# A change to a kernel

A Trainium2 kernel in raw Bass. Each change is traced through the code before it is run; then its result is given, and at the end why.

## The reference

~~~python
import numpy as np
import jax
import jax.numpy as jnp
def _softmax(x, axis=-1):
    return jax.nn.softmax(x, axis=axis)
def _gelu(x):
    return jax.nn.gelu(x, approximate=True)
def _silu(x):
    return jax.nn.silu(x)
def _sigmoid(x):
    return jax.nn.sigmoid(x)
def _layernorm(x, axis=-1, eps=1e-05):
    m = jnp.mean(x, axis=axis, keepdims=True)
    v = jnp.var(x, axis=axis, keepdims=True)
    return (x - m) / jnp.sqrt(v + eps)
def _scatter_add(tgt, idx, src, axis=0):
    return tgt.at[idx].add(src)
def _segment_sum(src, seg, n):
    return jax.ops.segment_sum(src, seg, n)
kernel_name = 'mk_adj_ffn_d1_adj_r2_2e9622'
def setup_inputs(seed: int=0):
    np.random.seed(seed)
    _w = jnp.asarray
    def _rec_inputs():
        import jax
        import jax.numpy as jnp
        _gk = jax.random.key(seed)
        x = -0.0005207 + 1.001 * jax.random.normal(jax.random.fold_in(_gk, 1), (64, 128, 128), jnp.float32)
        _w = (1.0 + jnp.arange(128, dtype=jnp.float32)) ** (-0.5)
        _w = _w / _w.mean()
        _pij = jnp.clip(0.0625 * _w[:, None] * _w[None, :], 0.0, 1.0)
        _a = jax.random.uniform(jax.random.fold_in(_gk, 2), (64, 128, 128)) < _pij
        adj = _a.astype(jnp.int32)
        return (x, adj)
    x, adj = _rec_inputs()
    def _L0_gnn_setup():
        import jax, jax.numpy as jnp
        import numpy as np
        ALPHA = 0.2
        NEG_INF = -9000000000000000.0
        key = jax.random.key(seed)
        k_h, k_adj, k_W, k_a = jax.random.split(key, 4)
        B, N, Din, Dout = (8, 512, 128, 128)
        h = jax.random.normal(k_h, (B, N, Din), dtype=jnp.float32)
        adj = jax.random.randint(k_adj, (B, N, N), 0, 2, dtype=jnp.int32)
        W = jax.random.normal(k_W, (Dout, Din), dtype=jnp.float32) * (1.0 / np.sqrt(Din))
        lim = np.float32(1.414 * np.sqrt(6.0 / (2 * Dout + 1)))
        a = jax.random.uniform(k_a, (2 * Dout, 1), dtype=jnp.float32, minval=-lim, maxval=lim)
        return {'h': h, 'adj': adj, 'W': W, 'a': a}
    _L0_gnn_all = _L0_gnn_setup()
    _L0_gnn_in = {k: v for k, v in _L0_gnn_all.items() if k in ('W', 'a')}
    del _L0_gnn_all
    def _L0_ffn_setup():
        import jax, jax.numpy as jnp
        import numpy as np
        D_MODEL = 128
        N_EXPERTS = 16
        HIDDEN = 256
        SCALE = 0.02
        key = jax.random.key(seed)
        ks = jax.random.split(key, 5)
        x = jax.random.normal(ks[0], (4, 4096, D_MODEL), dtype=jnp.float32)
        gate_w = jax.random.normal(ks[1], (D_MODEL, N_EXPERTS), dtype=jnp.float32) * SCALE
        gate_b = jnp.zeros((N_EXPERTS,), dtype=jnp.float32)
        w1 = jax.random.normal(ks[2], (N_EXPERTS, D_MODEL, HIDDEN), dtype=jnp.float32) * SCALE
        w2 = jax.random.normal(ks[3], (N_EXPERTS, D_MODEL, HIDDEN), dtype=jnp.float32) * SCALE
        w3 = jax.random.normal(ks[4], (N_EXPERTS, HIDDEN, D_MODEL), dtype=jnp.float32) * SCALE
        return {'x': x, 'gate_w': gate_w, 'gate_b': gate_b, 'w1': w1, 'w2': w2, 'w3': w3}
    _L0_ffn_all = _L0_ffn_setup()
    _L0_ffn_in = {k: v for k, v in _L0_ffn_all.items() if k in ('gate_w', 'gate_b', 'w1', 'w2', 'w3')}
    del _L0_ffn_all
    return {'x': x, 'adj': adj, 'L0_gnn_W': _L0_gnn_in['W'], 'L0_gnn_a': _L0_gnn_in['a'], 'L0_ffn_gate_w': _L0_ffn_in['gate_w'], 'L0_ffn_gate_b': _L0_ffn_in['gate_b'], 'L0_ffn_w1': _L0_ffn_in['w1'], 'L0_ffn_w2': _L0_ffn_in['w2'], 'L0_ffn_w3': _L0_ffn_in['w3']}
def reference(x, adj, L0_gnn_W, L0_gnn_a, L0_ffn_gate_w, L0_ffn_gate_b, L0_ffn_w1, L0_ffn_w2, L0_ffn_w3):
    import jax
    import jax.numpy as jnp
    def _L0_gnn_ref(h, adj, W, a):
        import jax, jax.numpy as jnp
        import numpy as np
        ALPHA = 0.2
        NEG_INF = -9000000000000000.0
        Wh = jnp.einsum('bnd,fd->bnf', h, W)
        F_ = Wh.shape[-1]
        a1 = a[:F_, 0]
        a2 = a[F_:, 0]
        src = Wh @ a1
        dst = Wh @ a2
        e = src[:, :, None] + dst[:, None, :]
        e = jnp.where(e > 0, e, ALPHA * e)
        e = jnp.where(adj > 0, e, NEG_INF)
        attention = jax.nn.softmax(e, axis=-1)
        h_prime = jnp.einsum('bij,bjf->bif', attention, Wh)
        return h_prime
    def _L0_ffn_ref(x, gate_w, gate_b, w1, w2, w3):
        import jax, jax.numpy as jnp
        import numpy as np
        D_MODEL = 128
        N_EXPERTS = 16
        HIDDEN = 256
        SCALE = 0.02
        n_experts = w1.shape[0]
        logits = jnp.einsum('bsd,de->bse', x, gate_w) + gate_b
        probs = jax.nn.softmax(logits, axis=-1)
        top_probs, top_idx = jax.lax.top_k(probs, 2)
        top_probs = top_probs / jnp.sum(top_probs, axis=-1, keepdims=True)
        dispatch = jnp.sum(jax.nn.one_hot(top_idx, n_experts, dtype=x.dtype) * top_probs[..., None], axis=-2)
        h1 = jnp.einsum('bsd,edh->bseh', x, w1)
        h2 = jnp.einsum('bsd,edh->bseh', x, w2)
        hidden = jax.nn.silu(h1) * h2
        expert_out = jnp.einsum('bseh,eho->bseo', hidden, w3)
        return jnp.einsum('bseo,bse->bso', expert_out, dispatch)
    x = x + _L0_gnn_ref(_layernorm(x, axis=-1), adj, L0_gnn_W, L0_gnn_a)
    x = x + _L0_ffn_ref(_layernorm(x, axis=-1), L0_ffn_gate_w, L0_ffn_gate_b, L0_ffn_w1, L0_ffn_w2, L0_ffn_w3)
    return x
_drawn_inputs = setup_inputs
def setup_inputs(seed=0):
    import zlib
    import numpy as np
    out = dict(_drawn_inputs(seed))
    spreads = {'L0_ffn_gate_b': (0.0, 0.8)}
    factors = {'L0_ffn_gate_w': 8.0, 'L0_ffn_w1': 8.0, 'L0_ffn_w2': 8.0, 'L0_ffn_w3': 8.0}
    for name, (base, spread) in spreads.items():
        noise = np.random.default_rng([zlib.crc32(name.encode()), seed]).standard_normal(out[name].shape)
        drawn = base * np.exp(spread * noise) if base else spread * noise
        out[name] = jnp.asarray(drawn.astype(out[name].dtype))
    for name, factor in factors.items():
        out[name] = (out[name] * factor).astype(out[name].dtype)
    return out
~~~

## The kernel

This version passes the check below. Parts that the changes do not touch are left out, as marked.

~~~python
import concourse.bass as bass
from concourse import mybir
from contextlib import ExitStack
F32 = mybir.dt.float32
BF16 = mybir.dt.bfloat16
I32 = mybir.dt.int32
U32 = mybir.dt.uint32
ALU = mybir.AluOpType
ACT = mybir.ActivationFunctionType
AX = mybir.AxisListType
def gat_moe_kernel(nc: bass.Bass, x, adj, gnn_w, gnn_a, gate_w, gate_b, w1, w2, w3, out):
    NG, N, D = x.shape
    P = 128
    assert N == P and D == P
    GG = 4
    NI = NG // GG
    NE = gate_w.shape[1]
    HID = w1.shape[2]
    HC = HID // P
    SLOPE, EPS = 0.2, 1e-5
    MASKED = 9e15 / SLOPE
    NSEG = 2
    TS = NG // NSEG
    IS = NI // NSEG
    QT = 4
    NT = -(-(2 * TS + NE - 1) // QT) * QT
    QS = NT // QT
    NQ = NSEG * QS
    ZC = NT // IS
    assert ZC * IS == NT
    DW = D + 1
    YB = 8
    CG = TS // QT
    CB = NQ - 3 * CG // 2
    assert CB % 2 == 0 and CB < NQ - YB
    xs = [nc.dram_tensor(f"sorted_rows{s}", (NT * P, DW), F32, kind="Internal").ap() for s in range(NSEG)]
    ys = [nc.dram_tensor(f"token_rows{s}", ((NT + 2 * TS) * P, D), F32, kind="Internal").ap() for s in range(NSEG)]
    ctx = ExitStack()
    with ctx:
        def sb(name, shape, dt=F32):
            return ctx.enter_context(nc.sbuf_tensor(name, shape, dt))
        def sem(name):
            return ctx.enter_context(nc.semaphore(name))
        X = sb("X", [P, NG, D])
        H2 = sb("H2", [P, NG, DW])
        DEST = sb("DEST", [P, NQ * QT], U32)
        W12 = sb("W12", [P, NE * 2 * HID])
        W3 = sb("W3", [P, NE * HC * D])
        LG = sb("LG", [P, NG, NE])
        GATE = sb("GATE", [P, 2, NG])
        ROW = sb("ROW", [P, NSEG, 2, TS], U32)
        EID = sb("EID", [1, NSEG * NT], I32)
        ident = sb("ident", [P, P])
        before = sb("before", [P, P])
# ... lines 55 to 57 left out
        e_rank = sb("e_rank", [P, NE])
        tile_no = sb("tile_no", [1, NT])
        half_neg = sb("half_neg", [P, GG])
        zeros = sb("zeros", [P, ZC, DW])
        Wg = sb("Wg", [P, D])
        a12 = sb("a12", [P, 2])
        a12b = sb("a12b", [P, 2, P])
        WgT = sb("WgT", [P, P])
        src_w = sb("src_w", [P, P])
        dst_w = sb("dst_w", [P, P])
        gw = sb("gw", [P, NE])
        gb = sb("gb", [P, NE])
        shared = sb("shared", [P, YB, GG * N])
        mask, lr, Wh = shared[:, 0:2, :], shared[:, 2:4, :], shared[:, 4:6, :]
        adj_t = shared[:, 6:8, :].bitcast(I32)
        stats = sb("stats", [P, 2, 2 * GG, 6])
# ... lines 74 to 87 left out
        TE = TS * NE
# ... lines 89 to 101 left out
        r_row = sb("r_row", [P, 2, TS])
        r_idf = sb("r_idf", [1, NT])
        r_id = sb("r_id", [1, NT, NE - 1])
        xs_t = sb("xs_t", [P, 2, QT, DW])
        xT = sb("xT", [P, 2, QT * P])
        sil = em[:].rearrange("p (k m) -> p k m", m=HC * P)
        w_t = sb("w_t", [P, QT, 2 * HID])
        hidT = prob[:].rearrange("p a (k m) -> p (a k) m", m=HC * P)
        yo = shared
        got = [b.rearrange("p a (k c d) -> p (a k) c d", c=2, d=D)
               for b in (hT[:], h2[:], shared[:, 0:2, :], shared[:, 2:4, :])]
        res, part = ([b.rearrange("p (k d) -> p k d", d=D) for b in bs]
                     for bs in ((h[:, 0, :], h[:, 1, :], shared[:, 4, :], shared[:, 5, :]),
                                (probT[:], h2T[:], shared[:, 6, :], shared[:, 7, :])))
        bank = [ctx.enter_context(nc.psum_tensor(f"bank{i}", [P, 512], F32)) for i in range(8)]
        loaded = [sem(f"loaded{i}") for i in range(2)]
        small_in = sem("small_in")
        weights_in = sem("weights_in")
        zeroed = [sem(f"zeroed{s}") for s in range(NSEG)]
        consts = sem("consts")
        const_steps = sem("const_steps")
        setup_v = sem("setup_v")
        setup_p = sem("setup_p")
# ... lines 125 to 140 left out
        scattered = [sem(f"scattered{s}") for s in range(NSEG)]
        xs_in, xs_turned, xT_ready = sem("xs_in"), sem("xs_turned"), sem("xT_ready")
        up_done, silu_ready, hid_ready = sem("up_done"), sem("silu_ready"), sem("hid_ready")
        down_done = sem("down_done")
        w_in = [sem(f"w_in{k}") for k in range(QT)]
        yo_ready, dest_ready, dest_steps = sem("yo_ready"), sem("dest_ready"), sem("dest_steps")
        y_sent = [sem(f"y_sent{i}") for i in range(YB)]
        y_in = [sem(f"y_in{i}") for i in range(4)]
        part_ready, res_ready = sem("part_ready"), sem("res_ready")
        out_stored = [sem(f"out_stored{i}") for i in range(4)]
        block = ctx.enter_context(nc.Block())
        def later(n, least):
            return not isinstance(n, int) or n >= least
        def phases(eng, iteration, route):
            def peeled(i):
                steps = {k: 0 <= i - k < NI for k in range(-1, 5)}
                iteration(i, i % 2, lambda k: steps[k])
# ... lines 158 to 171 left out
        def experts(engine, q):
            _, values = nc.values_load_multi_w_load_instructions(
                EID[0:1, bass.ds(q * QT, QT)], engines=(engine,), min_val=0, max_val=NE - 1,
                skip_runtime_bounds_check_because="a count over NE - 1 experts")
            return list(values)
        def group_beside(q):
            n = q - CB
            return 2 * (n // 3) + n % 3 if n >= 0 and n % 3 < 2 else None
        x_v = x.rearrange("g n d -> n g d")
        adj_v = adj.rearrange("g n m -> n g m")
        out_v = out.rearrange("g n d -> n g d")
        @block.sync
        def _(sp):
            def load_group(i, par):
                if later(i, 2):
                    sp.wait_ge(mask_ready, i - 1)
                    sp.wait_ge(bn1, i - 1)
                sp.dma_start(X[:, bass.ds(i * GG, GG), :], x_v[:, bass.ds(i * GG, GG), :]).then_inc(loaded[par], 16)
                sp.dma_start(adj_t[:, par, :].rearrange("p (g m) -> p g m", g=GG),
                             adj_v[:, bass.ds(i * GG, GG), :]).then_inc(loaded[par], 16)
            def zero_rows(s, c):
                sp.dma_start(xs[s][bass.ds(c * ZC * P, ZC * P), :].rearrange("(t p) n -> p t n", p=P), zeros[:]).then_inc(zeroed[s], 16)
            def keep(k, par):
                sp.wait_ge(h2_ready, k + 1)
                sp.dma_start(H2[:, bass.ds(k * GG, GG), 0:D],
                             h2[:, par, :].rearrange("p (g d) -> p g d", d=D)).then_inc(h2_kept[par], 16)
            w12 = W12[:].rearrange("p (e k h) -> p e k h", e=NE, k=2)
            def load_expert(e):
                for k, w in enumerate((w1, w2)):
                    sp.dma_start(w12[:, bass.ds(e, 1), k, :],
                                 w[bass.ds(e, 1), :, :].rearrange("e d h -> d e h")).then_inc(weights_in, 16)
                sp.dma_start(W3[:, bass.ds(e * (HC * D), HC * D)].rearrange("p (c o) -> p c o", c=HC),
                             w3[bass.ds(e, 1), :, :].rearrange("e (c p) o -> p (e c) o", p=P)).then_inc(weights_in, 16)
            load_group(0, 0)
            sp.dma_start(Wg[:], gnn_w).then_inc(small_in, 16)
            for k in range(2):
                sp.dma_start(a12[:, k:k + 1], gnn_a[k * D:(k + 1) * D, :]).then_inc(small_in, 16)
            sp.dma_start(gw[:], gate_w).then_inc(small_in, 16)
            sp.dma_start(gb[:], gate_b.rearrange("(o e) -> o e", o=1).broadcast_to([P, NE])).then_inc(small_in, 16)
            load_group(1, 1)
            sp.wait_ge(consts, 1)
            for c in range(4):
                load_group(c + 2, c % 2)
                if c == 3:
                    keep(0, 0)
                zero_rows(0, c)
                load_expert(c)
            with sp.Fori(0, (IS - 4) // 2) as r:
                c = r * 2 + 4
                for odd in range(2):
                    load_group(c + odd + 2, odd)
                    keep(c + odd - 3, 1 - odd)
                    zero_rows(0, c + odd)
                    load_expert(c + odd)
            with sp.Fori(0, (NI - 2 - IS) // 2) as r:
                c = r * 2
                for odd in range(2):
                    load_group(c + odd + IS + 2, odd)
                    keep(c + odd + IS - 3, 1 - odd)
                    zero_rows(1, c + odd)
                    load_expert(c + odd + IS)
            for c in range(NI - 2 - IS, IS):
                zero_rows(1, c)
                load_expert(c + IS)
            for k in range(NI - 5, NI):
                keep(k, k % 2)
            def load_quad(s, n, par):
                if later(n, 2):
                    sp.wait_ge(xs_turned, n - 1)
                    sp.wait_ge(dest_ready, n - 1)
                if later(n, 1):
                    sp.wait_ge(xs_in, 16 * n)
                sp.dma_start(xs_t[:, par, :, :],
                             xs[s][bass.ds((n - s * QS) * QT * P, QT * P), :].rearrange("(t p) n -> p t n", p=P))\
                  .then_inc(xs_in, 16)
            def load_results(s, j, b, after=None):
                if after is not None:
                    sp.wait_ge(res_ready, after + 1)
                sp.dma_start(got[b].rearrange("p k c d -> p k (c d)"),
                             ys[s][bass.ds((j - s * CG) * (QT * 2 * P) + NT * P, QT * 2 * P), :]
                             .rearrange("(k p c) d -> p k (c d)", p=P, c=2)).then_inc(y_in[b], 16)
            def store_group(j, b):
                sp.wait_ge(res_ready, j + 1)
                sp.dma_start(out_v[:, bass.ds(j * QT, QT), :], res[b]).then_inc(out_stored[b], 16)
            def results_there(s):
                for b in range(YB):
                    sp.wait_ge(y_sent[b], 16 * QT * len(range(b, QS * (s + 1), YB)))
            def load_up(q, after_third=None):
                for k, e in enumerate(experts(mybir.EngineType.SP, q)):
                    if later(q, 1):
                        sp.wait_ge(up_done, q * QT + k - (QT - 1))
                    sp.dma_start(w_t[:, k, :], W12[:, bass.ds(e * (2 * HID), 2 * HID)]).then_inc(w_in[k], 16)
                    if k == 2 and after_third is not None:
                        after_third()
            def loads(n, s, par, after_third=None):
                load_quad(s, n + 2, par)
                load_up(n + 1, after_third)
            sp.wait_ge(weights_in, 48 * NE)
            sp.wait_ge(eid_ready, 1)
            load_up(0)
            sp.wait_ge(scattered[0], 16 * 2 * TS)
            load_quad(0, 0, 0)
            load_quad(0, 1, 1)
            with sp.Fori(0, (QS - 2) // 2) as r:
                n = r * 2
                loads(n, 0, 0)
                loads(n + 1, 0, 1)
            sp.wait_ge(eid_ready, NSEG)
            sp.wait_ge(scattered[1], 16 * 2 * TS)
            with sp.Fori(0, (CB - (QS - 2)) // 2) as r:
                n = r * 2 + (QS - 2)
                loads(n, 1, 0)
                loads(n + 1, 1, 1)
            results_there(0)
            for b in range(2):
                load_results(0, b, b)
            for n in range(CB, NQ - 1):
                j = group_beside(n - 1)
                store = None if j is None else lambda: store_group(j, j % 2)
                if n < NQ - 2:
                    loads(n, 1, n % 2, store)
                else:
                    load_up(n + 1, store)
                if j is not None and j + 2 < CG:
                    load_results(0, j + 2, j % 2, after=j)
            store_group(CG - 1, 1)
            results_there(1)
            for b in range(4):
                load_results(1, CG + b, b)
            with sp.Fori(0, (CG - 4) // 4) as r:
                j = r * 4 + CG
                for b in range(4):
                    store_group(j + b, b)
                    load_results(1, j + b + 4, b, after=j + b)
            for b in range(4):
                store_group(2 * CG - 4 + b, b)
            for b in range(4):
                sp.wait_ge(out_stored[b], 16 * ((CG // 2 if b < 2 else 0) + CG // 4))
        @block.tensor
        def _(pe):
# ... lines 312 to 319 left out
            def turn(dst, src, last):
                for g in range(GG):
                    ins = nc.tensor.transpose(dst[:, g * P:(g + 1) * P], src(g), ident[:])
                ins.then_inc(last, 1)
            def iteration(i, par, has=lambda k: True):
                if has(2):
                    j = i - 2
# ... lines 327 to 387 left out
            XP, H, O = bank[0], bank[1:5], bank[5:7]
# ... lines 389 to 391 left out
            def turn_rows(q, par):
                pe.wait_ge(xs_in, 16 * (q + 1))
                if later(q, 1):
                    pe.wait_ge(xT_ready, q)
                turn(XP, lambda k: xs_t[:, par, k, 0:D], xs_turned)
            def up(q, par, k):
                pe.wait_ge(w_in[k], 16 * (q + 1))
                if k == 0:
                    pe.wait_ge(xT_ready, q + 1)
                if later(q, 1):
                    pe.wait_ge(hid_ready, q * QT + k - (QT - 1))
                for m in range(2 * HC):
                    ins = nc.tensor.matmul(H[k][:, m * P:(m + 1) * P], w_t[:, k, m * P:(m + 1) * P],
                                           xT[:, par, k * P:(k + 1) * P], start=True, stop=True)
                ins.then_inc(up_done, 1)
            def down(q, par, k, e):
                pe.wait_ge(hid_ready, q * QT + k + 1)
                if k == 0 and later(q, 2):
                    pe.wait_ge(yo_ready, q - 1)
                for c in range(HC):
                    ins = nc.tensor.matmul(O[par][:, k * D:(k + 1) * D], hidT[:, k, c * P:(c + 1) * P],
                                           W3[:, bass.ds(e * (HC * D) + c * D, D)], start=(c == 0), stop=(c == HC - 1))
                ins.then_inc(down_done, 1)
            def quad(q, par, e_last, e, last=False):
                for k in range(QT):
                    up(q, par, k)
                    if k == 1 and not last:
                        turn_rows(q + 1, 1 - par)
                    if k >= 2:
                        down(q, par, k - 2, e[k - 2])
                    elif e_last is not None:
                        down(q - 1, 1 - par, k + 2, e_last[k + 2])
            def load_experts(q):
                return experts(mybir.EngineType.PE, q)
# ... lines 426 to 440 left out
        def _(act):
# ... lines 442 to 490 left out
            def route(s):
                act.wait_ge(r_diff, s + 1)
                nc.scalar.activation(r_e[:, 1, :], r_e[:, 0, :], ACT.Exp).then_inc(r_exp, 1)
            phases(act, iteration, route)
            XP, H, O = bank[0], bank[1:5], bank[5:7]
            def copy_rows(q, par):
                act.wait_ge(xs_turned, q + 1)
                if later(q, 2):
                    act.wait_ge(up_done, (q - 1) * QT)
                nc.scalar.activation(xT[:, par, :], XP[:], ACT.Copy).then_inc(xT_ready, 1)
            def silu(t, k):
                act.wait_ge(up_done, t + 1)
                if later(t, 2):
                    act.wait_ge(hid_ready, t - 1)
                nc.scalar.activation(sil[:, k % 2, :], H[k][:, 0:HC * P], ACT.Silu).then_inc(silu_ready, 1)
            def copy_out(q, slot):
                act.wait_ge(down_done, (q + 1) * QT)
                if later(q, YB):
                    act.wait_ge(y_sent[slot], (q - slot) * (16 * QT) // YB)
                nc.scalar.activation(yo[:, slot, :], O[slot % 2][:], ACT.Copy).then_inc(yo_ready, 1)
            def quad(q, par, slot_last):
                for k in range(QT):
                    silu(q * QT + k, k)
                    if k == 1 and later(NQ - 2, q if isinstance(q, int) else 0):
                        copy_rows(q + 1, 1 - par)
                    if k == 2 and slot_last is not None:
                        copy_out(q - 1, slot_last)
# ... lines 518 to 529 left out
        def _(dve):
            TH, TP, TH2, E, WH, HP, LO, RT = bank
            V = nc.vector
            def carry():
                dve.wait_ge(const_steps, 10)
            def row(t, i, g):
                return t[:, bass.ds(i * GG + g, 1), :].rearrange("p a d -> p (a d)")
            def stats_of(i, batch_par, col, bn):
                for g in range(GG):
                    ins = V.bn_stats(stats[:, batch_par, col + g, :], row(X, i, g))
                ins.then_inc(bn, 1)
            def aggregate(batch_par, col, ag):
                for g in range(GG):
                    V.bn_aggr(mv[:, batch_par, col + g, :], stats[:, batch_par, col + g, :]).then_inc(ag, 1)
            def normalize(i, dst, col, batch_par):
                for g in range(GG):
                    ins = V.tensor_scalar(dst(g), row(X, i, g), mv[:, batch_par, col + g, 0:1],
                                          rstd[:, batch_par, col + g:col + g + 1], ALU.subtract, ALU.mult)
                return ins
            def add_eps(i, batch_par, col, ag, var):
                dve.wait_ge(ag, (i + 1) * GG)
                V.tensor_scalar(var_eps[:, batch_par, col:col + GG], mv[:, batch_par, col:col + GG, 1], EPS, None, ALU.add)\
                    .then_inc(var, 1)
            def first_stats(i, par):
                dve.wait_ge(loaded[par], 32 * (i // 2) + 32 if isinstance(i, int) else (i - par) * 16 + 32)
                return i
# ... lines 556 to 617 left out
            def link(ins):
                steps[0] += 1
                ins.then_inc(r_steps, 1)
                dve.wait_ge(r_steps, steps[0])
            def te(ap):
                return ap.rearrange("p (t e) -> p t e", e=NE)
            def route(s):
                def per_tile(ap):
                    return ap.rearrange("p (t o) -> p t o", o=1).broadcast_to([P, TS, NE])
                def per_expert(ap, n):
                    return ap.rearrange("p (o e) -> p o e", o=1).broadcast_to([P, n, NE])
                dve.wait_ge(logits_ready, (s + 1) * IS)
                logits = LG[:, s * TS:(s + 1) * TS, :]
                for c in range(2):
                    L = logits if c == 0 else te(r_l2[:])
# ... lines 633 to 688 left out
            H = bank[1:5]
            def gate_hidden(t, k):
                dve.wait_ge(silu_ready, t + 1)
                if later(t, QT):
                    dve.wait_ge(down_done, t - (QT - 1))
                V.tensor_tensor(hidT[:, k, :], sil[:, k % 2, :], H[k][:, HC * P:2 * HC * P], ALU.mult).then_inc(hid_ready, 1)
            def keep_dest(q, par):
                dve.wait_ge(xs_in, 16 * (q + 1))
                dest = DEST[:, bass.ds(q * QT, QT)]
                V.tensor_tensor(dest, dest, xs_t[:, par, :, D].bitcast(U32), ALU.max)\
                    .then_inc(dest_ready, 1)
            def quad(q, par_next=None, middle=None):
                for k in range(QT):
                    gate_hidden(q * QT + k, k)
                    if k == 1 and middle is not None:
                        middle()
                    if k == 1 and par_next is not None:
                        keep_dest(q + 1, par_next)
            def add_first(j, b, there):
                dve.wait_ge(y_in[b], there)
                for k in range(QT):
                    ins = V.scalar_tensor_tensor(part[b][:, k, :], got[b][:, k, 0, :], GATE[:, 0, bass.ds(j * QT + k, 1)],
                                                 row(X, j, k), ALU.mult, ALU.add)
                ins.then_inc(part_ready, 1)
            def add_second(j, b, stored):
                dve.wait_ge(part_ready, j + 1)
                if stored is not None:
                    dve.wait_ge(out_stored[b], stored)
                for k in range(QT):
                    ins = V.scalar_tensor_tensor(res[b][:, k, :], got[b][:, k, 1, :], GATE[:, 1, bass.ds(j * QT + k, 1)],
                                                 part[b][:, k, :], ALU.mult, ALU.add)
                ins.then_inc(res_ready, 1)
            def combine(j, b, there, stored):
                add_first(j, b, there)
                add_second(j, b, stored)
            keep_dest(0, 0)
            quad(0, 1)
            quad(1, 0)
            with dve.Fori(0, (CB - 2) // 2) as r:
                q = r * 2 + 2
                quad(q, 1)
                quad(q + 1, 0)
            for q in range(CB, NQ):
                j_last, j = group_beside(q - 1), group_beside(q)
                quad(q, 1 - q % 2 if q < NQ - 1 else None,
                     None if j_last is None else lambda: add_second(j_last, j_last % 2, 16 * (j_last // 2) if j_last >= 2 else None))
                if j is not None:
                    add_first(j, j % 2, 16 * (j // 2 + 1))
            seg0 = [16 * CG // 2 if b < 2 else 0 for b in range(4)]
            for b in range(4):
                combine(CG + b, b, seg0[b] + 16, seg0[b] or None)
            with dve.Fori(0, (CG - 4) // 4) as r:
                for b in range(4):
                    combine(r * 4 + (CG + 4 + b), b, r * 16 + (seg0[b] + 32), r * 16 + (seg0[b] + 16))
        @block.gpsimd
        def _(pool):
            g = nc.gpsimd
            g.memset(zeros[:], 0.0).then_inc(consts, 1)
            g.iota(H2[:, :, D].bitcast(I32), pattern=[[0, NSEG], [2 * P, TS]], base=NT * P, channel_multiplier=2).then_inc(dest_steps, 1)
            g.memset(half_neg[:], -0.5).then_inc(const_steps, 1)
            g.memset(ident[:], 0.0).then_inc(const_steps, 1)
            g.memset(before[:], 1.0).then_inc(const_steps, 1)
            g.memset(ones_bf[:], 1.0).then_inc(const_steps, 1)
            g.memset(e_before[:], 1.0).then_inc(const_steps, 1)
            pool.wait_ge(const_steps, 5)
            g.affine_select(out=ident[:], in_=ident[:], compare_op=ALU.not_equal, fill=1.0, base=0,
                            pattern=[[-1, P]], channel_multiplier=1).then_inc(const_steps, 1)
            g.affine_select(out=before[:], in_=before[:], compare_op=ALU.is_gt, fill=0.0, base=0,
                            pattern=[[1, P]], channel_multiplier=-1).then_inc(const_steps, 1)
            g.affine_select(out=e_before[:], in_=e_before[:], compare_op=ALU.is_gt, fill=0.0, base=0,
                            pattern=[[1, NE], [-1, NE]], channel_multiplier=0).then_inc(const_steps, 1)
            pool.wait_ge(const_steps, 8)
            g.tensor_copy(before_bf[:], before[:]).then_inc(const_steps, 1)
            g.iota(DEST[:].bitcast(I32), pattern=[[0, NSEG], [P, NT]], base=0, channel_multiplier=1)
            g.iota(e_rank[:], pattern=[[-1, NE]], base=NE, channel_multiplier=0, allow_small_or_imprecise_dtypes=True)
            g.iota(tile_no[:], pattern=[[1, NT]], base=0, channel_multiplier=0, allow_small_or_imprecise_dtypes=True).then_inc(const_steps, 1)
            def root(var, rstd_done, i, par, col, read):
                pool.wait_ge(var, i + 1)
                if i >= 2:
                    pool.wait_ge(read, i - 1)
                g.tensor_tensor(rstd[:, par, col:col + GG], var_eps[:, par, col:col + GG], half_neg[:], ALU.pow).then_inc(rstd_done, 1)
            def scatter(s, n):
                c, t = n // TS, n % TS
                if t == 0:
                    pool.wait_ge(rows_ready, 2 * s + c + 1)
                if n == TS:
                    pool.wait_ge(scattered[s], 16 * TS)
                    g.iota(H2[:, s * TS:(s + 1) * TS, D].bitcast(I32), pattern=[[2 * P, TS]], base=NT * P + 1,
                           channel_multiplier=2).then_inc(dest_steps, 1)
                    pool.wait_ge(dest_steps, 2 + s)
                pool.indirect_dma_start(xs[s], bass.IndirectOffsetOnAxis(ap=ROW[:, s, c, t:t + 1], axis=0),
                                        H2[:, s * TS + t, :], None).then_inc(scattered[s], 16)
            def send(q):
                pool.wait_ge(dest_ready, q + 1)
                pool.wait_ge(yo_ready, q + 1)
                for k in range(QT):
                    pool.indirect_dma_start(ys[q // QS], bass.IndirectOffsetOnAxis(ap=DEST[:, q * QT + k:q * QT + k + 1], axis=0),
                                            yo[:, q % YB, k * D:(k + 1) * D], None).then_inc(y_sent[q % YB], 16)
            n = 0
            for i in range(-1, NI + 2):
                if i == IS + 4:
                    pool.wait_ge(zeroed[0], 16 * IS)
                    for par in range(2):
                        pool.wait_ge(h2_kept[par], 8 * IS)
                if i >= IS + 4:
                    for _ in range(6):
# ... lines 795 to 799 left out
                    root(var2_ready, rstd2_ready, i - 2, i % 2, GG, h2_ready)
            for m in range(n, 2 * TS):
                scatter(0, m)
            pool.wait_ge(zeroed[1], 16 * IS)
            for par in range(2):
                pool.wait_ge(h2_kept[par], 8 * NI)
            AHEAD, EACH = 26, 5
            n = 0
            for q in range(NQ):
                for _ in range(AHEAD if q == 0 else EACH):
                    if n < 2 * TS:
                        scatter(1, n)
                        n += 1
                send(q)
_INS = ['x', 'adj', 'L0_gnn_W', 'L0_gnn_a', 'L0_ffn_gate_w', 'L0_ffn_gate_b', 'L0_ffn_w1', 'L0_ffn_w2', 'L0_ffn_w3']
_OUTS = [((64, 128, 128), 'float32')]
def kernel(**inputs):
    import numpy as _np
    import concourse.bacc as _bacc
    from concourse import mybir as _mybir
    from concourse.bass_utils import run_bass_kernel_spmd as _run
    nc = _bacc.Bacc("TRN2", target_bir_lowering=False, num_devices=1)
    arrays, args = {}, []
    for name in _INS:
        a = _np.ascontiguousarray(inputs[name])
        arrays[f"in_{name}_dram"] = a
        args.append(nc.dram_tensor(f"in_{name}_dram", a.shape, _mybir.dt.from_np(a.dtype), kind="ExternalInput").ap())
    for i, (shape, dtype) in enumerate(_OUTS):
        dt = _mybir.dt.from_np(_np.dtype(dtype))
        args.append(nc.dram_tensor(f"out_{i}_dram", shape, dt, kind="ExternalOutput").ap())
    gat_moe_kernel(nc, *args)
    r = _run(nc, [arrays], core_ids=[0])
    return r.results[0]["out_0_dram"]
~~~

## The check

Each version is built for the chip and then run in the instruction-level simulator with its race detector on. The run must end, and the outputs must be finite and agree with the reference within bounds. A version can fail by a data race, a semaphore race, a deadlock, NaN or inf, wrong values, a read of memory that it has not written, or a refusal by the build. The simulator fills memory that was never written with NaN and refuses most reads of bytes that still belong to an earlier tile.

## Change 1, to the kernel above

~~~diff
--- before.py
+++ after.py
@@ -26,15 +26,13 @@
     NT = -(-(2 * TS + NE - 1) // QT) * QT
     QS = NT // QT
     NQ = NSEG * QS
-    ZC = NT // IS
-    assert ZC * IS == NT
-    DW = D + 1
-    YB = 8
+    YB = 4
     CG = TS // QT
-    CB = NQ - 3 * CG // 2
-    assert CB % 2 == 0 and CB < NQ - YB
-    xs = [nc.dram_tensor(f"sorted_rows{s}", (NT * P, DW), F32, kind="Internal").ap() for s in range(NSEG)]
-    ys = [nc.dram_tensor(f"token_rows{s}", ((NT + 2 * TS) * P, D), F32, kind="Internal").ap() for s in range(NSEG)]
+    C0 = QS + 2
+    CB = C0 + 2
+    assert CB % 2 == 0 and C0 + 1 + 2 * CG <= NQ
+    xs = [nc.dram_tensor(f"sorted_rows{s}", (NT * P, D), F32, kind="Internal").ap() for s in range(NSEG)]
+    ys = [nc.dram_tensor(f"result_rows{s}", (NT * P, D), F32, kind="Internal").ap() for s in range(NSEG)]
     ctx = ExitStack()
     with ctx:
         def sb(name, shape, dt=F32):
@@ -42,8 +40,7 @@
         def sem(name):
             return ctx.enter_context(nc.semaphore(name))
         X = sb("X", [P, NG, D])
-        H2 = sb("H2", [P, NG, DW])
-        DEST = sb("DEST", [P, NQ * QT], U32)
+        H2 = sb("H2", [P, NG, D])
         W12 = sb("W12", [P, NE * 2 * HID])
         W3 = sb("W3", [P, NE * HC * D])
         LG = sb("LG", [P, NG, NE])
@@ -58,7 +55,6 @@
         e_rank = sb("e_rank", [P, NE])
         tile_no = sb("tile_no", [1, NT])
         half_neg = sb("half_neg", [P, GG])
-        zeros = sb("zeros", [P, ZC, DW])
         Wg = sb("Wg", [P, D])
         a12 = sb("a12", [P, 2])
         a12b = sb("a12b", [P, 2, P])
@@ -67,7 +63,7 @@
         dst_w = sb("dst_w", [P, P])
         gw = sb("gw", [P, NE])
         gb = sb("gb", [P, NE])
-        shared = sb("shared", [P, YB, GG * N])
+        shared = sb("shared", [P, 8, GG * N])
         mask, lr, Wh = shared[:, 0:2, :], shared[:, 2:4, :], shared[:, 4:6, :]
         adj_t = shared[:, 6:8, :].bitcast(I32)
         stats = sb("stats", [P, 2, 2 * GG, 6])
@@ -102,7 +98,7 @@
         r_row = sb("r_row", [P, 2, TS])
         r_idf = sb("r_idf", [1, NT])
         r_id = sb("r_id", [1, NT, NE - 1])
-        xs_t = sb("xs_t", [P, 2, QT, DW])
+        xs_t = sb("xs_t", [P, 2, QT, D])
         xT = sb("xT", [P, 2, QT * P])
         sil = em[:].rearrange("p (k m) -> p k m", m=HC * P)
         w_t = sb("w_t", [P, QT, 2 * HID])
@@ -117,8 +113,6 @@
         loaded = [sem(f"loaded{i}") for i in range(2)]
         small_in = sem("small_in")
         weights_in = sem("weights_in")
-        zeroed = [sem(f"zeroed{s}") for s in range(NSEG)]
-        consts = sem("consts")
         const_steps = sem("const_steps")
         setup_v = sem("setup_v")
         setup_p = sem("setup_p")
@@ -143,7 +137,7 @@
         up_done, silu_ready, hid_ready = sem("up_done"), sem("silu_ready"), sem("hid_ready")
         down_done = sem("down_done")
         w_in = [sem(f"w_in{k}") for k in range(QT)]
-        yo_ready, dest_ready, dest_steps = sem("yo_ready"), sem("dest_ready"), sem("dest_steps")
+        yo_ready = sem("yo_ready")
         y_sent = [sem(f"y_sent{i}") for i in range(YB)]
         y_in = [sem(f"y_in{i}") for i in range(4)]
         part_ready, res_ready = sem("part_ready"), sem("res_ready")
@@ -175,8 +169,10 @@
                 skip_runtime_bounds_check_because="a count over NE - 1 experts")
             return list(values)
         def group_beside(q):
-            n = q - CB
-            return 2 * (n // 3) + n % 3 if n >= 0 and n % 3 < 2 else None
+            n = q - (C0 + 3)
+            return n // 2 if n >= 0 and n % 2 == 0 else None
+        def stored_before(s, b):
+            return 16 * len(range(b, QS * (s + 1), YB))
         x_v = x.rearrange("g n d -> n g d")
         adj_v = adj.rearrange("g n m -> n g m")
         out_v = out.rearrange("g n d -> n g d")
@@ -189,11 +185,9 @@
                 sp.dma_start(X[:, bass.ds(i * GG, GG), :], x_v[:, bass.ds(i * GG, GG), :]).then_inc(loaded[par], 16)
                 sp.dma_start(adj_t[:, par, :].rearrange("p (g m) -> p g m", g=GG),
                              adj_v[:, bass.ds(i * GG, GG), :]).then_inc(loaded[par], 16)
-            def zero_rows(s, c):
-                sp.dma_start(xs[s][bass.ds(c * ZC * P, ZC * P), :].rearrange("(t p) n -> p t n", p=P), zeros[:]).then_inc(zeroed[s], 16)
             def keep(k, par):
                 sp.wait_ge(h2_ready, k + 1)
-                sp.dma_start(H2[:, bass.ds(k * GG, GG), 0:D],
+                sp.dma_start(H2[:, bass.ds(k * GG, GG), :],
                              h2[:, par, :].rearrange("p (g d) -> p g d", d=D)).then_inc(h2_kept[par], 16)
             w12 = W12[:].rearrange("p (e k h) -> p e k h", e=NE, k=2)
             def load_expert(e):
@@ -209,102 +203,85 @@
             sp.dma_start(gw[:], gate_w).then_inc(small_in, 16)
             sp.dma_start(gb[:], gate_b.rearrange("(o e) -> o e", o=1).broadcast_to([P, NE])).then_inc(small_in, 16)
             load_group(1, 1)
-            sp.wait_ge(consts, 1)
             for c in range(4):
                 load_group(c + 2, c % 2)
                 if c == 3:
                     keep(0, 0)
-                zero_rows(0, c)
                 load_expert(c)
             with sp.Fori(0, (IS - 4) // 2) as r:
                 c = r * 2 + 4
                 for odd in range(2):
                     load_group(c + odd + 2, odd)
                     keep(c + odd - 3, 1 - odd)
-                    zero_rows(0, c + odd)
                     load_expert(c + odd)
             with sp.Fori(0, (NI - 2 - IS) // 2) as r:
                 c = r * 2
                 for odd in range(2):
                     load_group(c + odd + IS + 2, odd)
                     keep(c + odd + IS - 3, 1 - odd)
-                    zero_rows(1, c + odd)
                     load_expert(c + odd + IS)
             for c in range(NI - 2 - IS, IS):
-                zero_rows(1, c)
                 load_expert(c + IS)
             for k in range(NI - 5, NI):
                 keep(k, k % 2)
             def load_quad(s, n, par):
                 if later(n, 2):
                     sp.wait_ge(xs_turned, n - 1)
-                    sp.wait_ge(dest_ready, n - 1)
                 if later(n, 1):
                     sp.wait_ge(xs_in, 16 * n)
                 sp.dma_start(xs_t[:, par, :, :],
                              xs[s][bass.ds((n - s * QS) * QT * P, QT * P), :].rearrange("(t p) n -> p t n", p=P))\
                   .then_inc(xs_in, 16)
-            def load_results(s, j, b, after=None):
-                if after is not None:
-                    sp.wait_ge(res_ready, after + 1)
-                sp.dma_start(got[b].rearrange("p k c d -> p k (c d)"),
-                             ys[s][bass.ds((j - s * CG) * (QT * 2 * P) + NT * P, QT * 2 * P), :]
-                             .rearrange("(k p c) d -> p k (c d)", p=P, c=2)).then_inc(y_in[b], 16)
+            def store_rows(s, q, slot):
+                sp.wait_ge(yo_ready, q + 1)
+                sp.dma_start(ys[s][bass.ds((q - s * QS) * QT * P, QT * P), :].rearrange("(t p) d -> p t d", p=P),
+                             yo[:, slot, :].rearrange("p (t d) -> p t d", d=D)).then_inc(y_sent[slot], 16)
             def store_group(j, b):
                 sp.wait_ge(res_ready, j + 1)
                 sp.dma_start(out_v[:, bass.ds(j * QT, QT), :], res[b]).then_inc(out_stored[b], 16)
-            def results_there(s):
-                for b in range(YB):
-                    sp.wait_ge(y_sent[b], 16 * QT * len(range(b, QS * (s + 1), YB)))
-            def load_up(q, after_third=None):
+            def load_up(q):
                 for k, e in enumerate(experts(mybir.EngineType.SP, q)):
                     if later(q, 1):
                         sp.wait_ge(up_done, q * QT + k - (QT - 1))
                     sp.dma_start(w_t[:, k, :], W12[:, bass.ds(e * (2 * HID), 2 * HID)]).then_inc(w_in[k], 16)
-                    if k == 2 and after_third is not None:
-                        after_third()
-            def loads(n, s, par, after_third=None):
-                load_quad(s, n + 2, par)
-                load_up(n + 1, after_third)
             sp.wait_ge(weights_in, 48 * NE)
             sp.wait_ge(eid_ready, 1)
             load_up(0)
             sp.wait_ge(scattered[0], 16 * 2 * TS)
             load_quad(0, 0, 0)
             load_quad(0, 1, 1)
-            with sp.Fori(0, (QS - 2) // 2) as r:
-                n = r * 2
-                loads(n, 0, 0)
-                loads(n + 1, 0, 1)
+            def step(n, s, odd, stored, slot):
+                load_quad(s, n + 2, odd)
+                load_up(n + 1)
+                if stored is not None:
+                    store_rows(stored, n - 1, slot)
+            for n in range(2):
+                step(n, 0, n % 2, 0 if n else None, (n - 1) % YB)
+            with sp.Fori(0, (QS - 4) // YB) as r:
+                n = r * YB + 2
+                for k in range(YB):
+                    step(n + k, 0, k % 2, 0, (k + 1) % YB)
             sp.wait_ge(eid_ready, NSEG)
             sp.wait_ge(scattered[1], 16 * 2 * TS)
-            with sp.Fori(0, (CB - (QS - 2)) // 2) as r:
-                n = r * 2 + (QS - 2)
-                loads(n, 1, 0)
-                loads(n + 1, 1, 1)
-            results_there(0)
-            for b in range(2):
-                load_results(0, b, b)
-            for n in range(CB, NQ - 1):
+            for n in range(QS - 2, QS + 2):
+                step(n, 1, n % 2, (n - 1) // QS, (n - 1) % YB)
+            for n in range(QS + 2, NQ - 2):
+                step(n, 1, n % 2, 1, (n - 1) % YB)
                 j = group_beside(n - 1)
-                store = None if j is None else lambda: store_group(j, j % 2)
-                if n < NQ - 2:
-                    loads(n, 1, n % 2, store)
-                else:
-                    load_up(n + 1, store)
-                if j is not None and j + 2 < CG:
-                    load_results(0, j + 2, j % 2, after=j)
-            store_group(CG - 1, 1)
-            results_there(1)
-            for b in range(4):
-                load_results(1, CG + b, b)
-            with sp.Fori(0, (CG - 4) // 4) as r:
-                j = r * 4 + CG
-                for b in range(4):
-                    store_group(j + b, b)
-                    load_results(1, j + b + 4, b, after=j + b)
-            for b in range(4):
-                store_group(2 * CG - 4 + b, b)
+                if j is not None:
+                    store_group(j, j % 2)
+            load_up(NQ - 1)
+            store_rows(1, NQ - 3, (NQ - 3) % YB)
+            j = group_beside(NQ - 3)
+            if j is not None:
+                store_group(j, j % 2)
+            for n in range(NQ - 2, NQ):
+                store_rows(1, n, n % YB)
+                j = group_beside(n)
+                if j is not None:
+                    store_group(j, j % 2)
+            for j in range(CG, 2 * CG):
+                store_group(j, j % 4)
             for b in range(4):
                 sp.wait_ge(out_stored[b], 16 * ((CG // 2 if b < 2 else 0) + CG // 4))
         @block.tensor
@@ -506,7 +483,7 @@
             def copy_out(q, slot):
                 act.wait_ge(down_done, (q + 1) * QT)
                 if later(q, YB):
-                    act.wait_ge(y_sent[slot], (q - slot) * (16 * QT) // YB)
+                    act.wait_ge(y_sent[slot], (q - slot) * 16 // YB)
                 nc.scalar.activation(yo[:, slot, :], O[slot % 2][:], ACT.Copy).then_inc(yo_ready, 1)
             def quad(q, par, slot_last):
                 for k in range(QT):
@@ -692,59 +669,47 @@
                 if later(t, QT):
                     dve.wait_ge(down_done, t - (QT - 1))
                 V.tensor_tensor(hidT[:, k, :], sil[:, k % 2, :], H[k][:, HC * P:2 * HC * P], ALU.mult).then_inc(hid_ready, 1)
-            def keep_dest(q, par):
-                dve.wait_ge(xs_in, 16 * (q + 1))
-                dest = DEST[:, bass.ds(q * QT, QT)]
-                V.tensor_tensor(dest, dest, xs_t[:, par, :, D].bitcast(U32), ALU.max)\
-                    .then_inc(dest_ready, 1)
-            def quad(q, par_next=None, middle=None):
+            def quad(q, middle=None):
                 for k in range(QT):
                     gate_hidden(q * QT + k, k)
                     if k == 1 and middle is not None:
                         middle()
-                    if k == 1 and par_next is not None:
-                        keep_dest(q + 1, par_next)
             def add_first(j, b, there):
                 dve.wait_ge(y_in[b], there)
                 for k in range(QT):
-                    ins = V.scalar_tensor_tensor(part[b][:, k, :], got[b][:, k, 0, :], GATE[:, 0, bass.ds(j * QT + k, 1)],
+                    ins = V.scalar_tensor_tensor(part[b][:, k, :], got[b][:, k, 0, :], GATE[:, 0, j * QT + k:j * QT + k + 1],
                                                  row(X, j, k), ALU.mult, ALU.add)
                 ins.then_inc(part_ready, 1)
             def add_second(j, b, stored):
                 dve.wait_ge(part_ready, j + 1)
-                if stored is not None:
+                if stored:
                     dve.wait_ge(out_stored[b], stored)
                 for k in range(QT):
-                    ins = V.scalar_tensor_tensor(res[b][:, k, :], got[b][:, k, 1, :], GATE[:, 1, bass.ds(j * QT + k, 1)],
+                    ins = V.scalar_tensor_tensor(res[b][:, k, :], got[b][:, k, 1, :], GATE[:, 1, j * QT + k:j * QT + k + 1],
                                                  part[b][:, k, :], ALU.mult, ALU.add)
                 ins.then_inc(res_ready, 1)
-            def combine(j, b, there, stored):
-                add_first(j, b, there)
-                add_second(j, b, stored)
-            keep_dest(0, 0)
-            quad(0, 1)
-            quad(1, 0)
+            quad(0)
+            quad(1)
             with dve.Fori(0, (CB - 2) // 2) as r:
                 q = r * 2 + 2
-                quad(q, 1)
-                quad(q + 1, 0)
+                quad(q)
+                quad(q + 1)
             for q in range(CB, NQ):
                 j_last, j = group_beside(q - 1), group_beside(q)
-                quad(q, 1 - q % 2 if q < NQ - 1 else None,
-                     None if j_last is None else lambda: add_second(j_last, j_last % 2, 16 * (j_last // 2) if j_last >= 2 else None))
+                quad(q, None if j_last is None else lambda: add_second(j_last, j_last % 2, 16 * (j_last // 2)))
                 if j is not None:
-                    add_first(j, j % 2, 16 * (j // 2 + 1))
-            seg0 = [16 * CG // 2 if b < 2 else 0 for b in range(4)]
-            for b in range(4):
-                combine(CG + b, b, seg0[b] + 16, seg0[b] or None)
-            with dve.Fori(0, (CG - 4) // 4) as r:
-                for b in range(4):
-                    combine(r * 4 + (CG + 4 + b), b, r * 16 + (seg0[b] + 32), r * 16 + (seg0[b] + 16))
+                    add_first(j, j % 2, 2 * QT * 16 * (j // 2 + 1))
+            if group_beside(NQ - 1) is not None:
+                j = group_beside(NQ - 1)
+                add_second(j, j % 2, 16 * (j // 2))
+            for j in range(CG, 2 * CG):
+                b = j % 4
+                before_b = CG // 2 if b < 2 else 0
+                add_first(j, b, 2 * QT * 16 * (before_b + (j - CG) // 4 + 1))
+                add_second(j, b, 16 * (before_b + (j - CG) // 4))
         @block.gpsimd
         def _(pool):
             g = nc.gpsimd
-            g.memset(zeros[:], 0.0).then_inc(consts, 1)
-            g.iota(H2[:, :, D].bitcast(I32), pattern=[[0, NSEG], [2 * P, TS]], base=NT * P, channel_multiplier=2).then_inc(dest_steps, 1)
             g.memset(half_neg[:], -0.5).then_inc(const_steps, 1)
             g.memset(ident[:], 0.0).then_inc(const_steps, 1)
             g.memset(before[:], 1.0).then_inc(const_steps, 1)
@@ -759,7 +724,6 @@
                             pattern=[[1, NE], [-1, NE]], channel_multiplier=0).then_inc(const_steps, 1)
             pool.wait_ge(const_steps, 8)
             g.tensor_copy(before_bf[:], before[:]).then_inc(const_steps, 1)
-            g.iota(DEST[:].bitcast(I32), pattern=[[0, NSEG], [P, NT]], base=0, channel_multiplier=1)
             g.iota(e_rank[:], pattern=[[-1, NE]], base=NE, channel_multiplier=0, allow_small_or_imprecise_dtypes=True)
             g.iota(tile_no[:], pattern=[[1, NT]], base=0, channel_multiplier=0, allow_small_or_imprecise_dtypes=True).then_inc(const_steps, 1)
             def root(var, rstd_done, i, par, col, read):
@@ -771,23 +735,20 @@
                 c, t = n // TS, n % TS
                 if t == 0:
                     pool.wait_ge(rows_ready, 2 * s + c + 1)
-                if n == TS:
-                    pool.wait_ge(scattered[s], 16 * TS)
-                    g.iota(H2[:, s * TS:(s + 1) * TS, D].bitcast(I32), pattern=[[2 * P, TS]], base=NT * P + 1,
-                           channel_multiplier=2).then_inc(dest_steps, 1)
-                    pool.wait_ge(dest_steps, 2 + s)
                 pool.indirect_dma_start(xs[s], bass.IndirectOffsetOnAxis(ap=ROW[:, s, c, t:t + 1], axis=0),
                                         H2[:, s * TS + t, :], None).then_inc(scattered[s], 16)
-            def send(q):
-                pool.wait_ge(dest_ready, q + 1)
-                pool.wait_ge(yo_ready, q + 1)
+            def fetch(j, b, after=None):
                 for k in range(QT):
-                    pool.indirect_dma_start(ys[q // QS], bass.IndirectOffsetOnAxis(ap=DEST[:, q * QT + k:q * QT + k + 1], axis=0),
-                                            yo[:, q % YB, k * D:(k + 1) * D], None).then_inc(y_sent[q % YB], 16)
+                    for c in range(2):
+                        if after is not None:
+                            pool.wait_ge(hid_ready, after + 2 * k + c)
+                        t = j * QT + k
+                        pool.indirect_dma_start(got[b][:, k, c, :], None, ys[t // TS],
+                                                bass.IndirectOffsetOnAxis(ap=ROW[:, t // TS, c, t % TS:t % TS + 1], axis=0))\
+                            .then_inc(y_in[b], 16)
             n = 0
             for i in range(-1, NI + 2):
                 if i == IS + 4:
-                    pool.wait_ge(zeroed[0], 16 * IS)
                     for par in range(2):
                         pool.wait_ge(h2_kept[par], 8 * IS)
                 if i >= IS + 4:
@@ -800,17 +761,21 @@
                     root(var2_ready, rstd2_ready, i - 2, i % 2, GG, h2_ready)
             for m in range(n, 2 * TS):
                 scatter(0, m)
-            pool.wait_ge(zeroed[1], 16 * IS)
             for par in range(2):
                 pool.wait_ge(h2_kept[par], 8 * NI)
-            AHEAD, EACH = 26, 5
-            n = 0
-            for q in range(NQ):
-                for _ in range(AHEAD if q == 0 else EACH):
-                    if n < 2 * TS:
-                        scatter(1, n)
-                        n += 1
-                send(q)
+            for m in range(2 * TS):
+                scatter(1, m)
+            for b in range(YB):
+                pool.wait_ge(y_sent[b], stored_before(0, b))
+            for j in range(CG):
+                if j >= 2:
+                    pool.wait_ge(res_ready, j - 1)
+                fetch(j, j % 2, C0 * QT + 2 * QT * j + 1)
+            for b in range(YB):
+                pool.wait_ge(y_sent[b], stored_before(1, b))
+            for j in range(CG, 2 * CG):
+                pool.wait_ge(res_ready, max(CG - 2 + j % 4 + 1 if j % 4 < 2 and j < CG + 4 else 0, j - 3 if j >= CG + 4 else 0))
+                fetch(j, j % 4)
 _INS = ['x', 'adj', 'L0_gnn_W', 'L0_gnn_a', 'L0_ffn_gate_w', 'L0_ffn_gate_b', 'L0_ffn_w1', 'L0_ffn_w2', 'L0_ffn_w3']
 _OUTS = [((64, 128, 128), 'float32')]
 def kernel(**inputs):
~~~

### Trace

1. Hunks in order.
- Constants: `ZC` with its assert and `DW` go; `YB` 8 to 4; `C0 = QS + 2`, `CB = C0 + 2`. `xs` is `(NT*P, D)`; `ys` is `(NT*P, D)`, result rows in sorted order.
- SBUF: `H2` and `xs_t` lose a column; `DEST` and `zeros` go; `shared` keeps 8 slots.
- Semaphores `zeroed`, `consts`, `dest_ready`, `dest_steps` go. `group_beside` changes, `stored_before` is new.
- SP: `zero_rows` and its calls go; `store_rows` writes `ys` by plain DMA; `load_results` goes; `step` is new.
- ACT: the `y_sent` threshold becomes `(q - slot) * 16 // YB`.
- DVE: `keep_dest` goes; combine thresholds become `2 * QT * 16 * ...`; the tail is unrolled.
- Pool: the zeroing memset and iotas go; `send` becomes `fetch`, a gather from `ys` through `ROW`; all `scatter(1, m)` run before fetching.

2. Sizes: NG=64, TS=32, NI=16, IS=8, NE=16. NT = ceil(79/4)*4 = 80, QS=20, NQ=40, CG=8, C0=22, CB=24. The assert `C0 + 1 + 2 * CG <= NQ` is 39 <= 40, and CB is even. SBUF use shrinks.

3. Do SP's slots follow q? Steps n=0,1: step 1 stores quad 0 in slot 0. The Fori has (20-4)//4 = 4 trips, n = 2..17. With n = 4r+2+k, the stored quad is 4r+1+k and the slot is (k+1)%4: r=0 gives quads 1..4 in slots 1,2,3,0; r=3 gives 13..16. Then n=18..21 stores 17,18,19 to segment 0 and 20 to segment 1, by `(n - 1) // QS`. n=22..37 stores 21..36, then 37, 38, 39 follow. Every quad is stored once.

4. Can ACT overwrite a slot still being stored? `copy_out(q)` waits `(q - slot)*16//4`: q=4, slot 0 gives 16; q=20 gives 80; q=39, slot 3 gives 144. These are exactly the earlier full stores of the slot, one in flight at a time. The ACT calls that supply slots are partly left out (lines 518 to 529); nothing is concluded from them.

5. Can SP and the engines block each other? At n=10, `load_quad(0, 12, 0)` waits `xs_turned` 11, from turning quad 10 inside quad 9. `load_up(11)` ends on `up_done` 44, quad 10 whole. `store_rows` of quad 9 waits `yo_ready` 10, and ACT copies quad 9 within quad 10. The weights for quad 11 are already issued by then. At the end `load_up(39)` precedes the store of 37, which needs only quad 38. No cycle.

6. Pool's fetch gate for segment 0: `stored_before(0, b)` = 16*5 = 80. Could quad 20's store help reach 80 in slot 0? Its copy waits for 80 first, so no later increment can stand in. For segment 1 the value is 160, all ten stores per slot.

7. Fetch pacing and buffers. j=0 waits `hid_ready` 89 to 96; j=7 waits up to 152, below 160. `add_first(j)` follows quad 25+2j, later than the last pacing value 96+8j. Fetch j waits `res_ready` j-1, set by `add_second(j-2)` in quad 22+2j. `y_in` thresholds: eight gathers of 16 = 128 per group; j=0 needs 128, j=6 needs 512, j=8 needs 640, j=12 needs 768. All match. A shared semaphore for eight gathers is safe because the full sum is awaited, and the next fetch of the buffer waits for its result.

8. Second half of fetches: j=8 waits 7 (group 6 used `got[0]`), j=9 waits 8, j=10 and 11 wait 0, j=12 waits 9, j=15 waits 12. `got[2]` and `got[3]` are `shared[:, 0:4]`, which is now `yo`; the `y_sent` waits at 160 cover their last reads. `part`/`res` 2 and 3 use slots 4 to 7, outside `yo`. `h2` for `got[1]` is free after `h2_kept` 128 and the `y_sent` waits at 80, which follow TensorE's transposes of it. No overlap remains.

9. Output stores: n=26 stores group 0, n=36 group 5, then 6 after store 37 and 7 after store 39. Group 6's result comes in quad 38, which has its weights. `add_second(8)` waits `out_stored[0]` 64, four stores of groups 0,2,4,6. Final waits are 96 and 32. These agree.

10. What went away with `zero_rows`: the only writer of all rows of `xs`. Who writes those rows now? `scatter` writes `ROW[:, s, c, t:t + 1]` for c in 0..1, t in 0..31: 64*128 = 8192 rows per segment. `xs[s]` has NT*P = 10240. So at least 2048 rows per segment have no writer, whatever the routing and whatever the hidden `route` lines compute.

11. Are those rows read? `load_quad(s, n, par)` reads `QT*P` = 512 consecutive rows for every n in 0..39, 20 loads of 512 = 10240 per segment. `wait_ge(scattered[0], 16 * 2 * TS)` orders it after the scatters but adds no bytes. The read of never-written DRAM is certain on any schedule.

12. Where do the values go? `xs_t` passes through `turn`, the TensorE transpose against `ident`, which the Trainium skill's TensorE page describes as a matmul with transpose mode, `in.T @ identity`. If it multiplies, NaN times 0 spreads to every token of a partly filled tile. If it only moves data, NaN stays in the padding columns of `xT`, then in `H`, `sil`, `hidT`, `O` and `yo`, and padding rows of `ys`; `fetch` takes only rows named by `ROW`, so the output could stay finite. Either way NaN is carried by ACT and DVE instructions.

13. Weighing: slots, thresholds and buffer reuse close. The certain fault is the load of 2048 or more unwritten `xs` rows per segment, met at `load_quad` before any computed NaN. The uncertainty is whether the check objects to padding that never reaches the output. The forecast is a failure as a read of unwritten memory, with NaN on the way as the nearest alternative.

Verdict before the run: it reads memory that it has not written, or goes out of bounds (chance of passing: 36 in 100).

### Result

The version produced NaN or inf.

~~~text
NonfiniteError: sorted_rows0 has 1280 nan elements, 1.953125%
~~~

## Trying a fix

Steps 10 and 11 found this fault. The message's 1280 elements at 1.953125% imply 65536 read, one 512-by-128 `load_quad` of `sorted_rows0`, with NaN equal to ten rows. The repair must zero both `xs` tensors before any scatter, since only padding lacks data.

~~~diff
--- before.py
+++ after.py
@@ -27,4 +27,6 @@
     QS = NT // QT
     NQ = NSEG * QS
+    ZC = NT // IS
+    assert ZC * IS == NT
     YB = 4
     CG = TS // QT
@@ -56,4 +58,5 @@
         tile_no = sb("tile_no", [1, NT])
         half_neg = sb("half_neg", [P, GG])
+        zeros = sb("zeros", [P, ZC, D])
         Wg = sb("Wg", [P, D])
         a12 = sb("a12", [P, 2])
@@ -114,4 +117,6 @@
         small_in = sem("small_in")
         weights_in = sem("weights_in")
+        zeroed = [sem(f"zeroed{s}") for s in range(NSEG)]
+        consts = sem("consts")
         const_steps = sem("const_steps")
         setup_v = sem("setup_v")
@@ -186,4 +191,6 @@
                 sp.dma_start(adj_t[:, par, :].rearrange("p (g m) -> p g m", g=GG),
                              adj_v[:, bass.ds(i * GG, GG), :]).then_inc(loaded[par], 16)
+            def zero_rows(s, c):
+                sp.dma_start(xs[s][bass.ds(c * ZC * P, ZC * P), :].rearrange("(t p) n -> p t n", p=P), zeros[:]).then_inc(zeroed[s], 16)
             def keep(k, par):
                 sp.wait_ge(h2_ready, k + 1)
@@ -204,8 +211,10 @@
             sp.dma_start(gb[:], gate_b.rearrange("(o e) -> o e", o=1).broadcast_to([P, NE])).then_inc(small_in, 16)
             load_group(1, 1)
+            sp.wait_ge(consts, 1)
             for c in range(4):
                 load_group(c + 2, c % 2)
                 if c == 3:
                     keep(0, 0)
+                zero_rows(0, c)
                 load_expert(c)
             with sp.Fori(0, (IS - 4) // 2) as r:
@@ -214,4 +223,5 @@
                     load_group(c + odd + 2, odd)
                     keep(c + odd - 3, 1 - odd)
+                    zero_rows(0, c + odd)
                     load_expert(c + odd)
             with sp.Fori(0, (NI - 2 - IS) // 2) as r:
@@ -220,6 +230,8 @@
                     load_group(c + odd + IS + 2, odd)
                     keep(c + odd + IS - 3, 1 - odd)
+                    zero_rows(1, c + odd)
                     load_expert(c + odd + IS)
             for c in range(NI - 2 - IS, IS):
+                zero_rows(1, c)
                 load_expert(c + IS)
             for k in range(NI - 5, NI):
@@ -711,4 +723,5 @@
         def _(pool):
             g = nc.gpsimd
+            g.memset(zeros[:], 0.0).then_inc(consts, 1)
             g.memset(half_neg[:], -0.5).then_inc(const_steps, 1)
             g.memset(ident[:], 0.0).then_inc(const_steps, 1)
@@ -750,4 +763,5 @@
             for i in range(-1, NI + 2):
                 if i == IS + 4:
+                    pool.wait_ge(zeroed[0], 16 * IS)
                     for par in range(2):
                         pool.wait_ge(h2_kept[par], 8 * IS)
@@ -762,4 +776,5 @@
             for m in range(n, 2 * TS):
                 scatter(0, m)
+            pool.wait_ge(zeroed[1], 16 * IS)
             for par in range(2):
                 pool.wait_ge(h2_kept[par], 8 * NI)
~~~

Eight clears of ten 128-row tiles cover all 10240 rows per segment, and Pool waits for 128 on each `zeroed` semaphore before that segment's scatters. Padding becomes zero while result rows stay in sorted order and are gathered. `zeros` costs 5120 bytes per partition, less than its earlier form. The main risk is a fault that the NaN hid, such as the left-out ACT calls with `YB` of 4; the printed slot and gather counts agree. Chance of passing: 83 in 100.

The patched version passed the check.

The run confirms that writing the padding cures the fault; the patched version was not run on a chip. Each segment's clears precede its own scatters; for segment 0 this takes the first scatters to stand in the left-out lines 795 to 799, under `if i >= IS + 4:` and so after the wait on `zeroed[0]`. "before any scatter" asks for too much: the patch still clears `xs[1]` after segment 0's scatters may have begun. It gives up the change's removal of `zeros` and the clearing DMAs, and keeps the store and fetch scheme. Both segments are mended; no hunk was tested alone.

## Why change 1 failed

The deciding rule is the check's: memory never written holds NaN, and a wait on `scattered` orders the load without supplying bytes. Before the change, `zero_rows` wrote the rows that no token reaches, and the waits on `zeroed` put that ahead of the scatters.

Harm on a chip is unclear. The up and down matmuls keep each token apart. `turn`, however, mixes a tile's rows if the transpose really multiplies.

The trace in hindsight. The forecast had the right cause but the wrong form of failure: it expected a refusal as an unwritten read, and the run reported NaN elements. Steps 10 and 11 decided the case and hold on every schedule.

Step 12's remark about `fetch` can be read from the code: `fetch` and `scatter` index with the same `ROW` entries, so the gathered rows are the scattered ones.

The result settles the doubt in step 13: the check objects to NaN padding in the DRAM buffer itself. It leaves open the question in step 12, whether the transpose spreads NaN. The patched version leaves the slots and the thresholds of the store and fetch scheme, recounted in steps 3 to 9, as they were, and passes.

To carry over. When a change drops the zero fill of a padded buffer filled by scatter, compare the rows the scatter can write with the rows later loaded in bulk. A surplus read of such an F32 DRAM buffer is a NaN in this simulator even if no padding row reaches the output.
